# A change to a kernel

A Trainium2 kernel in raw Bass. Each change is traced through the code before it is run; then its result is given, and at the end why.

## The inputs

From the reference program:

~~~python
kernel_name = 'mk_adaln_d1_jaxref_r8_ed7e6e'
~~~

The reference program's inputs, by name, type and shape:

~~~text
L0_attn_x: float32 [16, 512, 128]
L0_attn_norm_g: float32 [128]
L0_attn_norm_b: float32 [128]
L0_attn_f_Win: float32 [512, 128]
L0_attn_f_convw: float32 [256, 1, 4]
L0_attn_f_convb: float32 [256]
L0_attn_f_Wx: float32 [40, 256]
L0_attn_f_Wdt: float32 [256, 8]
L0_attn_f_bdt: float32 [256]
L0_attn_f_Alog: float32 [256, 16]
L0_attn_f_D: float32 [256]
L0_attn_f_Wout: float32 [128, 256]
L0_attn_b_Win: float32 [512, 128]
L0_attn_b_convw: float32 [256, 1, 4]
L0_attn_b_convb: float32 [256]
L0_attn_b_Wx: float32 [40, 256]
L0_attn_b_Wdt: float32 [256, 8]
L0_attn_b_bdt: float32 [256]
L0_attn_b_Alog: float32 [256, 16]
L0_attn_b_D: float32 [256]
L0_attn_b_Wout: float32 [128, 256]
L0_ffn_gate_w: float32 [128, 8]
L0_ffn_ew1: float32 [8, 128, 256]
L0_ffn_ew2: float32 [8, 128, 256]
L0_ffn_ew3: float32 [8, 256, 128]
L0_ffn_sw1: float32 [128, 256]
L0_ffn_sw2: float32 [128, 256]
L0_ffn_sw3: float32 [256, 128]
L0_c: float32 [16, 128]
L0_wmod: float32 [128, 768]
~~~

## The kernel

This version passes the check below. Parts that the changes do not touch are left out, as marked.

~~~python
import concourse.bass as bass
from concourse import mybir
from contextlib import ExitStack
NB, T, D = 16, 512, 128
P = 128
NT = T // P
E = 2 * D
NH = E // P
N = 16
R = 8
TAPS = 4
NX = 8
NE = NX + 1
HID = 2 * D
EPS = 1e-5
STEPS = 2 * N
PAD = TAPS - 1
KINDS = 6
U, XD, DT, Z = 0, 2, 3, 5
PREP = 7
PIECES = 1 + 2 * PREP + NH
POSTB, PROJ, H2T, GATE, DOWN = 0, 2, 3, 4, 5
PREP_SLOT = (19, 0)
# ... lines 24 to 29 stand in the diff
DOWN_SLOTS = [slot for slot in range(10, 31) if slot not in (12, 13, 23)]
def piece(d, kind, half=0):
    return 1 + PREP * d + kind + half
def xn_piece(b):
    return 0 if isinstance(b, int) and b == 0 else PIECES * b - NH
def post_piece(b, half):
    no_xn = 1 if isinstance(b, int) and b == NB - 1 else 0
    return PIECES * b + PIECES - 1 + half - no_xn
def up_at(slot):
    return UP_SLOTS.index(slot) if slot in UP_SLOTS else None
def down_at(slot):
    return divmod(DOWN_SLOTS.index(slot), 2) if slot in DOWN_SLOTS else None
ORDER = [NX] + list(range(NX))
def adaln_mamba_moe(nc, t, out):
# ... lines 44 to 46 left out
    with ctx:
# ... lines 48 to 51 left out
        def sem(name):
            return ctx.enter_context(nc.semaphore(name))
        ident = sb("ident", [P, P])
        iota8 = sb("iota8", [P, NX])
        wdt_nat = [sb(f"wdt_nat{d}", [P, NH, R]) for d in range(2)]
        convw = [sb(f"convw{d}", [P, NH, TAPS]) for d in range(2)]
        convb = [sb(f"convb{d}", [P, NH]) for d in range(2)]
        bdt = [sb(f"bdt{d}", [P, NH]) for d in range(2)]
        skip = [sb(f"skip{d}", [P, NH]) for d in range(2)]
        alog = [sb(f"alog{d}", [P, NH, N]) for d in range(2)]
        aneg = [sb(f"aneg{d}", [P, NH, N]) for d in range(2)]
        wcT = [sb(f"wcT{d}", [D, NH, TAPS, P]) for d in range(2)]
        wzT = [sb(f"wzT{d}", [D, NH, P]) for d in range(2)]
        wxT = [sb(f"wxT{d}", [P, NH, R + 2 * N]) for d in range(2)]
        wdtT = [sb(f"wdtT{d}", [R, NH, P]) for d in range(2)]
        wout_both = sb("woutT", [P, 2, NH, D])
        woutT = [wout_both[:, d, :, :] for d in range(2)]
        norm = sb("norm", [P, 2])
# ... lines 70 to 72 left out
        w3 = sb("w3", [P, NE, 2, D])
# ... lines 74 to 76 left out
        cT = sb("cT", [D, NB])
        gsgn = sb("gsgn", [NB, 2, D])
        gabs = sb("gabs", [NB, 2, D])
        modA = sb("modA", [P, 3, D])
# ... lines 81 to 91 left out
        z1 = sb("z1", [P, NT, D])
        xn = sb("xn", [P, NT, D])
        xnT = sb("xnT", [D, T + 2 * PAD])
# ... lines 95 to 97 left out
        diag = sb("diag", [P, 2, NH, P])
        th = sb("th", [P, 4, T])
        u = [sb(f"u{d}", [P, NH, T]) for d in range(2)]
        zs = [sb(f"zs{d}", [P, NH, T]) for d in range(2)]
        xd = sb("xd", [R + 2 * N, T])
        xb = sb("xb", [P, NH, T])
        ab = sb("ab", [P, NH, T])
        dt_ = [sb(f"dt{d}", [P, NH, T]) for d in range(2)]
        v = [sb(f"v{d}", [P, NH, T]) for d in range(2)]
        bb = sb("bb", [P, 2, 2, T])
        bt = sb("bt", [P, 2, NH, T])
# ... lines 109 to 122 left out
        win_tap = [part(bt[:, :, :, :], P, d * NH * TAPS * D, [NH, TAPS, D]) for d in range(2)]
        win_nat = [part(g_[:, :, :, :], P, d * 4 * D, [4, D]) for d in range(2)]
        wx_nat = [part(g_[:, :, :, :], R + 2 * N, 8 * D + d * E, [E]) for d in range(2)]
        wout_nat = [part(g_[:, :, :, :], D, 12 * D + d * E, [E]) for d in range(2)]
        wmod = part(acc[0][:, :, :, :], D, 0, [KINDS * D])
        mod = part(acc[1][:, :, :, :], NB, 0, [KINDS, D])
# ... lines 129 to 153 left out
        psA = ps("psA", [P, NH * T])
        psY = ps("psY", [P, NT * E])
        psP = ps("psP", [P, T])
        F0 = ps("F0", [P, T])
        F1 = ps("F1", [P, T])
# ... lines 159 to 179 stand in the diff
        h1_s = sem("h1_s")
        hx_s = sem("hx_s")
        hxK_s = sem("hxK_s")
        wg_s = sem("wg_s")
        pP_full = sem("pP_full")
        pP_free = sem("pP_free")
        xh_s = sem("xh_s")
        th_s = sem("th_s")
        sp_s = sem("sp_s")
        dt_s = sem("dt_s")
        v_s = sem("v_s")
        brow_out = sem("brow_out")
        bb_in = [sem(f"bb_in{k}") for k in range(2)]
        cb_in = [sem(f"cb_in{k}") for k in range(2)]
        bt_s = sem("bt_s")
# ... lines 195 to 213 left out
        act_s = sem("act_s")
        facc_s = sem("facc_s")
        gw_s = sem("gw_s")
        wts_s = sem("wts_s")
        o_s = sem("o_s")
# ... lines 219 to 225 stand in the diff
        def wait(eng, s, value):
            if not (isinstance(value, int) and value <= 0):
                eng.wait_ge(s, value)
        def passes(eng, body):
            body(0, True, False, False)
            body(1, True, True, False)
            for b in range(2, NB - 1):
                body(b, True, True, False)
            body(NB - 1, True, True, True)
            body(NB, False, True, True)
# ... lines 236 to 242 stand in the diff
                for d in range(2):
# ... lines 244 to 260 stand in the diff
                    (w2[:, 0:NX, :], t["ew2"].rearrange("e d h -> d e h")),
                    (w3[:, 0:NX, :, :], t["ew3"].rearrange("e (k p) d -> p e k d", p=P)),
                    (w1[:, NX, :], t["sw1"]),
# ... lines 264 to 278 stand in the diff
                sp.wait_ge(pP_free, PIECES * b + piece(d, XD) + 1)
                sp.dma_start(bc_dram[d], xd[R:R + 2 * N, :]).then_inc(brow_out, 16)
            def rows_in(b, d, pair):
                used = 2 * (N * b + N * d // 2 + pair - 1)
                if pair == 0:
                    sp.wait_ge(brow_out, 16 * (2 * b + d + 1))
                wait(sp, bt_s, used)
                src = bc_dram[d, 2 * pair:2 * pair + 2, :].rearrange("n t -> (n t)").unsqueeze(0)
                sp.dma_start(bb[:, pair % 2, :, :].rearrange("p n t -> p (n t)"), src.broadcast_to([P, 2 * T]))\
                    .then_inc(bb_in[pair % 2], 16)
                wait(sp, g_s, 2 * used)
# ... lines 290 to 296 stand in the diff
            def body(b, scan, ffn, last):
                for slot in range(STEPS):
                    if scan and slot == PREP_SLOT[1] + XD_AT + 1:
                        rows_out(b, 1)
                    if scan and not last and slot == PREP_SLOT[0] + XD_AT + 1:
                        rows_out(b + 1, 0)
                    if slot % 2 == 0:
                        step = slot + 4
                        if scan and step < STEPS:
# ... lines 306 to 310 left out
                    if scan and slot == X2_SLOT:
                        wait(sp, wg_s, b)
                        row = mod_dram[bass.ds(b, 1), 2 * D:3 * D].broadcast_to([P, D])
                        sp.dma_start(modG[:, :], row).then_inc(modG_in, 16)
                    if slot == 0 and not (isinstance(b, int) and b < 2):
                        store(b - 2)
            def early(b, scan, ffn, last):
                if ffn:
                    fb = b - 1
                    wait(sp, o_s, 2 * fb)
                    row = mod_dram[bass.ds(fb, 1), 5 * D:6 * D].broadcast_to([P, D])
                    sp.dma_start(modF[:, :], row).then_inc(modF_in, 16)
# ... lines 323 to 335 left out
        def _(pool):
# ... lines 337 to 349 left out
            def bmul(step, d, n):
                wait(pool, h_s, NH * (step - 1))
                if n == 0:
                    pool.wait_ge(v_s, bmul.unit)
                if n % 2 == 0:
                    pool.wait_ge(bb_in[n // 2 % 2], 64 * bmul.unit + 16 * (n // 4) - 48)
                g.tensor_tensor(bt[:, n % 2, :, :], v[d][:, :, :],
                                bb[:, n // 2 % 2, n % 2, :].unsqueeze(1).broadcast_to([P, NH, T]),
                                ALU.mult).then_inc(bt_s, 1)
# ... lines 359 to 365 left out
            def norms(b, slot):
                if slot == RSTD_SLOT:
                    if isinstance(b, int) and b == 0:
                        pool.wait_ge(const_ok, CONSTS)
                    pool.wait_ge(lnA, 16 * b + 8)
                    wait(pool, zA, 8 * b)
                    moments(stat, rstd, rstdA, 8 * b)
                if slot == H1_SLOT:
                    pool.wait_ge(zA, 8 * b + 4)
                    pool.wait_ge(modA_in, 16 * b + 16)
                    wait(pool, pP_full, xn_piece(b - 1) + 1)
                    g.tensor_tensor(xn[:, :, :], z1[:, :, :], over_tiles(modA[:, 1, :]), ALU.mult).then_inc(h1_s, 1)
                    pool.wait_ge(h1_s, 2 * b + 1)
                    g.tensor_tensor(z1[:, :, :], xn[:, :, :], over_tiles(modA[:, 0, :]), ALU.add).then_inc(h1_s, 1)
                if slot == HX_SLOT:
                    wait(pool, hxK_s, b)
                    g.tensor_tensor(hx[:, :, :], z1[:, :, :], over_tiles(modA[:, 2, :]), ALU.mult).then_inc(hx_s, 1)
                if slot == HX_SLOT + 2:
                    pool.wait_ge(hx_s, 2 * b + 1)
                    g.tensor_tensor(hx[:, :, :], hx[:, :, :], x[:, :, :], ALU.add).then_inc(hx_s, 1)
                if slot == RSTD2_SLOT:
                    pool.wait_ge(lnA, 16 * b + 16)
                    moments(stat, rstd, rstdA, 8 * b + 4)
# ... lines 389 to 414 left out
            def ffn_side(fb, slot):
                if slot == GATE_SLOT + 2:
                    pool.wait_ge(ge_s, fb + 1)
                    g.tensor_tensor(gs[:, :], ge[:, :], ones[:, :], ALU.add).then_inc(gw_s, 1)
# ... lines 419 to 432 left out
            def gated_weights(b):
                pool.wait_ge(modG_in, 16 * b + 16)
                wait(pool, F2_full, (DOWN + NE) * (b - 1) + PROJ + 1)
                g.tensor_tensor(wg[:, :, :, :].rearrange("p a k d -> p (a k) d"),
                                wout_both[:, :, :, :].rearrange("p a k d -> p (a k) d"),
                                over_tiles(modG[:, :]), ALU.mult).then_inc(wg_s, 1)
            def side(b, slot, prep_b, prep_f, post_f):
                if post_f and slot == WG_SLOT:
                    gated_weights(b)
                if prep_f is not None:
                    norms(prep_f, slot)
                    if slot == PREP_SLOT[0] + DT_AT + 3:
                        make_dt(prep_f, 0)
                    if slot == PREP_SLOT[0] + V_AT:
                        make_v(prep_f, 0)
                if prep_b and slot == PREP_SLOT[1] + DT_AT + 3:
# ... lines 449 to 458 stand in the diff
                        nxt = slot + 1
                        if nxt < STEPS:
                            bmul.unit = 2 * b + 1 + nxt // N
                            bmul(STEPS * b + nxt, nxt // N, nxt % N)
                        elif not last:
                            bmul.unit = 2 * b + 3
                            bmul(STEPS * b + nxt, 0, 0)
                    if slot == 0 and not (isinstance(b, int) and b < 2):
                        output(b - 2)
                    if scan:
                        side(b, slot, True, None if last else b + 1, True)
                    if ffn:
                        ffn_side(b - 1, slot)
            passes(pool, body)
            output(NB - 1)
# ... lines 474 to 500 stand in the diff
                for half in range(NH):
                    wait(act_e, g_s, NH * (step - 1) + half + 1)
                    s.activation(psA[:, half * T:half * T + T], dt_[d][:, half, :], ACT.Exp,
                                 scale=aneg[d][:, half, n:n + 1]).then_inc(a_s, 1)
            def keep_y(b, d):
                act_e.wait_ge(y_s, STEPS * b + N * (d + 1))
                wait(act_e, F2_full, (DOWN + NE) * (b - 1) + PROJ + 1)
                for half in range(NH):
                    s.activation(yg[d][:, half, :], psY[:, half * T:half * T + T], ACT.Copy).then_inc(acc_s, 1)
            def take(b, pos):
                act_e.wait_ge(pP_full, PIECES * b + pos + 1)
            def silu(b, d, kind, half):
                at = (0 if kind == U else 2) + half
                take(b, piece(d, kind, half))
                if kind == U:
                    s.activation(psP[:, :], psP[:, :], ACT.Identity, scale=0.5,
                                 bias=convb[d][:, half:half + 1]).then_inc(xh_s, 1)
                    act_e.wait_ge(xh_s, 4 * b + 2 * d + half + 1)
                s.activation(th[:, at, :], psP[:, :], ACT.Tanh).then_inc(th_s, 1)
            def prep(b, d, k):
                if k - U_AT in (1, 4):
                    silu(b, d, U, (k - U_AT) // 3)
                if k == XD_AT:
                    take(b, piece(d, XD))
                    wait(act_e, brow_out, 16 * (2 * b + d))
                    s.activation(xd[:, :], psP[0:R + 2 * N, :], ACT.Copy).then_inc(pP_free, 1)
                if k - DT_AT in (0, 1):
# ... lines 528 to 530 left out
                    wait(act_e, dt_s, 2 * b + d)
                    s.activation(ab[:, half, :], psP[:, :], ACT.Abs, bias=bdt[d][:, half:half + 1]).then_inc(sp_s, 1)
                    s.activation(xb[:, half, :], psP[:, :], ACT.Relu,
                                 bias=bdt[d][:, half:half + 1]).then_inc(pP_free, 1)
# ... lines 535 to 538 left out
            def ln1p(b, d):
                act_e.wait_ge(sp_s, 5 * (2 * b + d) + 4)
                s.activation(ab[:, :, :], ab[:, :, :], ACT.Ln, bias=1.0).then_inc(sp_s, 1)
                s.preload_act_table(ACT.Exp)
            def normalize(dst, x_, stat_, rstd_, sig):
                for i in range(NT):
                    s.activation(dst[:, i, :], x_[:, i, :], ACT.Identity, scale=rstd_[:, i:i + 1],
                                 bias=stat_[:, i, 4:5]).then_inc(sig, 1)
            def norms(b, slot):
                if slot == Z1_SLOT:
                    act_e.wait_ge(rstdA, 8 * b + 4)
                    wait(act_e, hx_s, 2 * b)
                    normalize(z1, x, stat, rstd, zA)
                if slot == XNORM_SLOT:
                    act_e.wait_ge(rstdA, 8 * b + 8)
                    normalize(xn, z1, stat, rstd, zA)
            def side(b, slot, prep_b, prep_f):
                if prep_f is not None:
                    norms(prep_f, slot)
                    if slot == XN_SLOT:
                        act_e.wait_ge(pP_full, xn_piece(prep_f) + 1)
                        s.activation(xnT[:, PAD:PAD + T], psP[:, :], ACT.Identity, scale=norm[:, 0:1],
                                     bias=norm[:, 1:2]).then_inc(pP_free, 1)
                    prep(prep_f, 0, slot - PREP_SLOT[0])
                if prep_b:
                    prep(b, 1, slot - PREP_SLOT[1])
            def expert_turns(fb, k):
                if k is not None:
                    at = 2 * NE * fb + k
                    act_e.wait_ge(F0_full, at + 1)
                    wait(act_e, pf_s, at - 1)
                    s.activation(tf[:, k % 2, :], F0[:, :], ACT.Tanh, scale=0.5).then_inc(tf_s, 1)
                    act_e.wait_ge(F1_full, at + 1)
                    wait(act_e, act_s, at - 2)
                    s.activation(gf[:, k % 3, :], F1[:, :], ACT.Copy).then_inc(F1_free, 1)
            def ffn_side(fb, slot):
                if slot == LN3_SLOT + 1:
                    act_e.wait_ge(rstdF_s, 4 * fb + 4)
                    wait(act_e, F2_full, (DOWN + NE) * fb)
                    normalize(zF, x2, statF, rstdF, zF_s)
                if slot == H2T_SLOT:
                    act_e.wait_ge(F2_full, (DOWN + NE) * fb + H2T + 1)
                    act_e.wait_ge(modF_in, 32 * fb + 32)
                    s.activation(h2T[:, :], F2[:, :], ACT.Identity, scale=modC[:, 1:2], bias=modC[:, 0:1])\
                        .then_inc(F2_free, 1)
                if slot == GATE_SLOT + 1:
                    act_e.wait_ge(gate_s, GATES * fb + GATE_D)
                    s.activation(ge[:, :], gd[:, :], ACT.Exp).then_inc(ge_s, 1)
                if down_at(slot) == (0, 1):
# ... lines 588 to 599 stand in the diff
                    if slot == 0 and ffn:
                        keep_y(b - 1, 1)
                    if slot == N and scan:
                        keep_y(b, 0)
                    if ffn:
                        expert_turns(b - 1, up_at(slot - 1))
                    if scan and nxt < STEPS:
                        exps(STEPS * b + nxt, b, nxt // N, nxt % N)
                    elif scan and not last:
                        exps(STEPS * b + nxt, b + 1, 0, 0)
                    if scan and not last and slot == PREP_SLOT[0] + LN1P_AT:
                        ln1p(b + 1, 0)
                    if scan and slot == PREP_SLOT[1] + LN1P_AT:
                        ln1p(b, 1)
                    if scan:
                        if slot == X2_SLOT + 2:
                            wait(act_e, F2_free, (DOWN + 1) * (b - 1) + PROJ + 1)
                            act_e.wait_ge(hx_s, 2 * b + 2)
                            s.activation(hxK[:, :, :], hx[:, :, :], ACT.Copy).then_inc(hxK_s, 1)
                    if ffn:
# ... lines 620 to 625 stand in the diff
            w = nc.vector
            w.memset(xnT[:, 0:PAD], 0.0).then_inc(const_ok, 1)
# ... lines 628 to 660 stand in the diff
                for half in range(NH):
                    dve.wait_ge(a_s, NH * step + half + 1)
                    ah = psA[:, half * T:half * T + T][:, order]
                    w.tensor_tensor_scan(ah, ah, bt[:, n % 2, half, :][:, order], 0.0, ALU.mult, ALU.add)\
                        .then_inc(h_s, 1)
            def read_out(step, b, d, n, half):
# ... lines 667 to 671 left out
                w.tensor_tensor(g_[:, n % 2, half, :], psA[:, half * T:half * T + T], cb[:, n // 2 % 2, n % 2, :],
                                ALU.mult).then_inc(g_s, 1)
# ... lines 674 to 680 left out
            def norms(b, slot):
                if slot == STAT_SLOT:
                    dve.wait_ge(x_in, 16 * b + 16)
                    wait(dve, rstdA, 8 * b)
                    statistics(x, st, stat, lnA, 16 * b)
                if slot == STAT2_SLOT:
                    dve.wait_ge(h1_s, 2 * b + 2)
                    statistics(z1, st, stat, lnA, 16 * b + 8)
            def silu(b, d, kind, half):
# ... lines 690 to 695 left out
                dst = (u if kind == U else zs)[d][:, half, :]
# ... lines 697 to 748 left out
            def expert_sum(fb, slot):
                down = down_at(slot)
                if down and down[0] and down[1]:
# ... lines 752 to 757 left out
                    for i in range(NT):
                        w.scalar_tensor_tensor(facc[:, i, :], F2[:, i * D:i * D + D],
                                               wts[:, i, ORDER[e]:ORDER[e] + 1], facc[:, i, :],
                                               ALU.mult, ALU.add).then_inc(facc_s, 1)
# ... lines 762 to 776 left out
                if slot == GATE_SLOT + 3:
                    gate_weights(fb)
            def side(b, slot, prep_b, prep_f, post_f):
                if prep_f is not None:
                    norms(prep_f, slot)
# ... lines 782 to 789 stand in the diff
                    step = STEPS * b + slot
# ... lines 791 to 796 stand in the diff
                        read_out(step, b, slot // N, slot % N, 1)
                    if scan_:
                        side(b, slot, True, None if last else b + 1, True)
                    if ffn:
# ... lines 801 to 804 left out
            passes(dve, body)
        @block.tensor
        def _(pe):
            m = nc.tensor
            pe.wait_ge(ident_ok, 2)
# ... lines 810 to 838 stand in the diff
                for half in range(NH):
                    pe.wait_ge(g_s, NH * step + half + 1)
                    for i in range(NT):
                        last = m.matmul(psY[:, half * T + i * P:half * T + i * P + P],
                                        g_[:, n % 2, half, i * P:i * P + P], ident[:, :], is_transpose=True,
                                        start=(n == 0 and i == 0), stop=(n == N - 1),
                                        skip_group_check=True)
                last.then_inc(y_s, 1)
            def prep(b, d, k):
                def open_piece(kind, half=0):
                    wait(pe, pP_free, PIECES * b + piece(d, kind, half))
                if k - U_AT in (0, 1, 3, 4):
# ... lines 851 to 853 left out
                    for j in (2, 3) if late else (0, 1):
                        lo = j if d == 0 else 2 * PAD - j
                        last = m.matmul(psP[:, :], wcT[d][:, half, j, :], xnT[:, lo:lo + T],
                                        start=(j == 0), stop=(j == TAPS - 1))
                    if late:
                        last.then_inc(pP_full, 1)
                    return
                if k == XD_AT:
                    open_piece(XD)
                    for half in range(NH):
                        last = m.matmul(psP[0:R + 2 * N, :], wxT[d][:, half, :], u[d][:, half, :],
                                        start=(half == 0), stop=(half == NH - 1))
                    last.then_inc(pP_full, 1)
# ... lines 867 to 873 left out
            def skip_and_turn(bank, d, half):
                m.matmul(bank[:, :], diag[:, d, half, :], u[d][:, half, :], start=True, stop=False)
                for i in range(NT):
                    last = m.matmul(bank[:, i * P:i * P + P], acc[d][:, half, i, :], ident[:, :],
                                    start=False, stop=(i == NT - 1))
                return last
            def side(b, slot, prep_b, prep_f, post_f):
                if post_f and slot in (POST_F_SLOT, POST_F_SLOT + 1):
                    half = slot - POST_F_SLOT
                    pe.wait_ge(acc_s, 4 * b + 2)
                    wait(pe, pP_free, post_piece(b, half))
                    skip_and_turn(psP, 0, half).then_inc(pP_full, 1)
                if prep_f is not None:
                    if slot == XN_SLOT:
                        pe.wait_ge(zA, 8 * prep_f + 8)
                        wait(pe, pP_free, xn_piece(prep_f))
                        for i in range(NT):
                            last = m.transpose(psP[:, i * P:i * P + P], xn[:, i, :], ident[:, :])
                        last.then_inc(pP_full, 1)
                    prep(prep_f, 0, slot - PREP_SLOT[0])
                if prep_b:
                    prep(b, 1, slot - PREP_SLOT[1])
            def ffn_side(fb, slot):
                free = (DOWN + 1) * fb
                if slot - POSTB_SLOT in (0, 1):
                    half = slot - POSTB_SLOT
                    if half == 0:
                        pe.wait_ge(acc_s, 4 * fb + 4)
                        wait(pe, facc_s, NX * NT * fb)
                    else:
                        pe.wait_ge(F2_free, free + POSTB + half)
                    skip_and_turn(F2, 1, half).then_inc(F2_full, 1)
# ... lines 906 to 911 stand in the diff
                        last = m.transpose(F2[:, i * P:i * P + P], zF[:, i, :], ident[:, :])
                    last.then_inc(F2_full, 1)
                k = up_at(slot)
                if k is not None:
                    x_, half = ORDER[k // 2], k % 2
# ... lines 917 to 925 left out
            def ffn_late(fb, slot):
                free = (DOWN + 1) * fb
                if slot - PROJ_SLOT in (0, 1):
                    if slot == PROJ_SLOT:
                        pe.wait_ge(pP_free, post_piece(fb, NH))
                        pe.wait_ge(F2_free, free + PROJ)
                        pe.wait_ge(wg_s, fb + 1)
                    for i in (0, 1) if slot == PROJ_SLOT else (2, 3):
                        for k in range(2 * NH):
                            last = m.matmul(F2[:, i * D:i * D + D], yg[k // NH][:, k % NH, i * P:i * P + P],
                                            wg[:, k // NH, k % NH, :], start=(k == 0), stop=(k == 2 * NH - 1))
                    if slot == PROJ_SLOT + 1:
                        last.then_inc(F2_full, 1)
                if slot == GATE_SLOT:
                    pe.wait_ge(F2_free, free + GATE)
                    for i in range(NT):
                        last = m.matmul(F2[:, i * NX:(i + 1) * NX], h2T[:, i * P:i * P + P], gate_w[:, :],
                                        start=True, stop=True)
                    last.then_inc(F2_full, 1)
                down = down_at(slot)
                if down:
# ... lines 947 to 952 left out
                            pe.wait_ge(facc_s, NX * NT * fb + NT * (e - 1))
                    for i in (2 * part, 2 * part + 1):
                        for half in range(2):
                            last = m.matmul(F2[:, i * D:i * D + D], act[:, e % 3, half, i * P:i * P + P],
# ... lines 957 to 964 stand in the diff
                    if slot > 0 and scan_:
                        sum_y(step - 1, 4 * b + 2 * ((slot - 1) // N), (slot - 1) % N)
                    elif slot == 0 and ffn:
                        sum_y(step - 1, 4 * b - 2, N - 1)
# ... lines 969 to 1000 left out
~~~

## The check

Each version is built for the chip and then run in the instruction-level simulator with its race detector on. The run must end, and the outputs must be finite and agree with the reference within bounds. A version can fail by a data race, a semaphore race, a deadlock, NaN or inf, wrong values, a read of memory that it has not written, or a refusal by the build. The simulator fills memory that was never written with NaN and refuses most reads of bytes that still belong to an earlier tile. The race detector takes semaphore waits and drains, with what follows from them, as order. Queue order serves between TensorE's matmuls and transposes, except in the row-tile case below; on another engine it does not order a compute instruction's write after an earlier compute instruction's read, whatever the distance. It also counts as data races, when nothing orders them, two engines on one PSUM bank and 32-partition quadrant, reads included; two matmuls from different row tiles of one tiling mode into one bank and quadrant; and two Pool instructions in which different Q7 cores both read or both write the same 16 partitions, the cores being counted from each operand's start partition. A wait on an engine's compute instruction covers its earlier compute instructions. Most reads of SBUF or PSUM bytes last written under another tensor's name are refused, padding included.

## Change 1, to the kernel above

~~~diff
--- before.py
+++ after.py
@@ -24,6 +24,7 @@
 U_AT, XD_AT, DT_AT, LN1P_AT, Z_AT, V_AT = 0, 6, 7, 9, 10, 11
 STAT_SLOT, RSTD_SLOT, Z1_SLOT, H1_SLOT, STAT2_SLOT, RSTD2_SLOT, XNORM_SLOT, XN_SLOT = 8, 9, 10, 12, 13, 14, 15, 16
 HX_SLOT, WG_SLOT = 21, 25
+HALVE_SLOT = 13
 POST_F_SLOT = 17
 POSTB_SLOT, PROJ_SLOT, X2_SLOT, LN3_SLOT, H2T_SLOT, GATE_SLOT = 1, 3, 4, 4, 6, 7
 UP_SLOTS = [slot for slot in range(7, 28) if slot not in (9, 10, 22)]
@@ -159,21 +160,27 @@
         F2 = ps("F2", [P, T])
         bc_dram = nc.dram_tensor("bc_rows", (2, 2 * N, T), f32, kind="Internal").ap()
         mod_dram = nc.dram_tensor("mod_table", (NB, KINDS * D), f32, kind="Internal").ap()
-        loaded = sem("loaded")
+        w_in = [sem(f"w_in{d}") for d in range(2)]
+        small_in = sem("small_in")
+        ffn_in = sem("ffn_in")
         diag_ok = sem("diag_ok")
         c_loaded = sem("c_loaded")
+        wmod_in = sem("wmod_in")
         const_ok = sem("const_ok")
         ident_ok = sem("ident_ok")
         taps_ok = sem("taps_ok")
         wt_tr = sem("wt_tr")
         wt_ev = sem("wt_ev")
+        a_exp = sem("a_exp")
         halved = sem("halved")
+        w3_half = sem("w3_half")
         c_step = sem("c_step")
         mod_mm = sem("mod_mm")
         mod_v = sem("mod_v")
         mod_out = sem("mod_out")
         x_in = sem("x_in")
         modA_in = sem("modA_in")
+        ga_in = sem("ga_in")
         lnA = sem("lnA")
         rstdA = sem("rstdA")
         zA = sem("zA")
@@ -219,7 +226,7 @@
         out_d = sem("out_d")
         GATES = 14
         GATE_D = 12
-        LOADS = 16 * 27
+        LARGE, SMALL, FFN_LOADS = 16 * 5, 16 * 10, 16 * 7
         MOD_STEPS = 12
         CONSTS = 7
         block = ctx.enter_context(nc.Block())
@@ -236,7 +243,7 @@
         @block.sync
         def _(sp):
             sp.dma_start(c_nat[:, :], t["c"]).then_inc(c_loaded, 16)
-            sp.dma_start(wmod[:, :], t["wmod"]).then_inc(c_loaded, 16)
+            sp.dma_start(wmod[:, :], t["wmod"]).then_inc(wmod_in, 16)
             sp.dma_start(x[:, :, :], t["x"][0:1].rearrange("a (k p) d -> p (a k) d", p=P)).then_inc(x_in, 16)
             small = nc.allow_non_contiguous_dma(reason="small weight columns")
             with small:
@@ -244,17 +251,34 @@
                     w = t["fb"[d]]
                     for dst, src in (
                         (win_nat[d][:, :, :], w["Win"].rearrange("(k p) d -> p k d", p=P)),
+                        (convw[d][:, :, :], w["convw"].rearrange("(k p) a j -> p k (a j)", p=P)),
                         (wx_nat[d][:, :], w["Wx"]),
                         (wdt_nat[d][:, :, :], w["Wdt"].rearrange("(k p) r -> p k r", p=P)),
                         (wout_nat[d][:, :], w["Wout"]),
-                        (convw[d][:, :, :], w["convw"].rearrange("(k p) a j -> p k (a j)", p=P)),
+                    ):
+                        sp.dma_start(dst, src).then_inc(w_in[d], 16)
+                sp.wait_ge(mod_v, 2)
+                sp.dma_start(mod_dram[:, 0:2 * D], mod[:, 0:2, :].rearrange("b k d -> b (k d)")).then_inc(mod_out, 16)
+                for d in range(2):
+                    w = t["fb"[d]]
+                    for dst, src in (
                         (convb[d][:, :], w["convb"].rearrange("(k p) -> p k", p=P)),
                         (bdt[d][:, :], w["bdt"].rearrange("(k p) -> p k", p=P)),
-                        (skip[d][:, :], w["D"].rearrange("(k p) -> p k", p=P)),
+                    ):
+                        sp.dma_start(dst, src).then_inc(small_in, 16)
+                sp.wait_ge(mod_out, 16)
+                sp.dma_start(modA[:, 0:2, :].rearrange("p k d -> p (k d)"),
+                             mod_dram[0:1, 0:2 * D].broadcast_to([P, 2 * D])).then_inc(modA_in, 16)
+                for d in range(2):
+                    w = t["fb"[d]]
+                    for dst, src in (
                         (alog[d][:, :, :], w["Alog"].rearrange("(k p) n -> p k n", p=P)),
                         (norm[:, d:d + 1], t["norm_g" if d == 0 else "norm_b"].rearrange("(p a) -> p a", a=1)),
+                        (skip[d][:, :], w["D"].rearrange("(k p) -> p k", p=P)),
                     ):
-                        sp.dma_start(dst, src).then_inc(loaded, 16)
+                        sp.dma_start(dst, src).then_inc(small_in, 16)
+                sp.wait_ge(mod_v, MOD_STEPS)
+                sp.dma_start(mod_dram[:, 2 * D:], mod[:, 2:, :].rearrange("b k d -> b (k d)")).then_inc(mod_out, 16)
                 for dst, src in (
                     (gate_w[:, :], t["gate_w"]),
                     (w1[:, 0:NX, :], t["ew1"].rearrange("e d h -> d e h")),
@@ -264,15 +288,13 @@
                     (w2[:, NX, :], t["sw2"]),
                     (w3[:, NX, :, :], t["sw3"].rearrange("(k p) d -> p k d", p=P)),
                 ):
-                    sp.dma_start(dst, src).then_inc(loaded, 16)
-            sp.wait_ge(mod_v, MOD_STEPS)
-            sp.dma_start(mod_dram, mod[:, :, :].rearrange("b k d -> b (k d)")).then_inc(mod_out, 16)
-            sp.wait_ge(mod_out, 16)
+                    sp.dma_start(dst, src).then_inc(ffn_in, 16)
+            sp.wait_ge(mod_out, 32)
+            sp.dma_start(modA[:, 2, :], mod_dram[0:1, 2 * D:3 * D].broadcast_to([P, D])).then_inc(ga_in, 16)
             def load(b):
-                wait(sp, hx_s, 2 * b)
-                if not (isinstance(b, int) and b == 0):
-                    sp.dma_start(x[:, :, :], t["x"][bass.ds(b, 1)].rearrange("a (k p) d -> p (a k) d", p=P))\
-                        .then_inc(x_in, 16)
+                sp.wait_ge(hx_s, 2 * b)
+                sp.dma_start(x[:, :, :], t["x"][bass.ds(b, 1)].rearrange("a (k p) d -> p (a k) d", p=P))\
+                    .then_inc(x_in, 16)
                 row = mod_dram[bass.ds(b, 1), 0:3 * D].broadcast_to([P, 3 * D])
                 sp.dma_start(modA[:, :, :].rearrange("p k d -> p (k d)"), row).then_inc(modA_in, 16)
             def rows_out(b, d):
@@ -290,7 +312,6 @@
                 src = bc_dram[d, N + 2 * pair:N + 2 * pair + 2, :].rearrange("n t -> (n t)").unsqueeze(0)
                 sp.dma_start(cb[:, pair % 2, :, :].rearrange("p n t -> p (n t)"), src.broadcast_to([P, 2 * T]))\
                     .then_inc(cb_in[pair % 2], 16)
-            load(0)
             rows_out(0, 0)
             rows_in(0, 0, 0)
             rows_in(0, 0, 1)
@@ -449,10 +470,14 @@
                     make_dt(b, 1)
                 if prep_b and slot == PREP_SLOT[1] + V_AT:
                     make_v(b, 1)
-            for slot in range(STEPS):
-                side(-1, slot, False, 0, False)
-            bmul.unit = 1
-            bmul(0, 0, 0)
+            norms(0, RSTD_SLOT)
+            norms(0, RSTD2_SLOT)
+            pool.wait_ge(h1_s, 2)
+            pool.wait_ge(ga_in, 16)
+            norms(0, HX_SLOT)
+            norms(0, HX_SLOT + 2)
+            pool.wait_ge(v_s, 1)
+            pool.wait_ge(bb_in[0], 16)
             def body(b, scan, ffn, last):
                 for slot in range(STEPS):
                     if scan:
@@ -474,27 +499,23 @@
         @block.scalar
         def _(act_e):
             s = nc.scalar
-            act_e.wait_ge(c_loaded, 32)
+            act_e.wait_ge(c_loaded, 16)
             s.activation(c_th[:, :], c_nat[:, :], ACT.Tanh, scale=0.5).then_inc(c_step, 1)
             act_e.wait_ge(c_step, 3)
             s.activation(cT[:, :], F0[:, 0:NB], ACT.Copy).then_inc(c_step, 1)
-            act_e.wait_ge(loaded, LOADS)
-            for d in range(2):
-                s.activation(aneg[d][:, :, :], alog[d][:, :, :], ACT.Exp).then_inc(halved, 1)
-            act_e.wait_ge(halved, 2)
-            for d in range(2):
-                s.activation(aneg[d][:, :, :], aneg[d][:, :, :], ACT.Copy, scale=-1.0).then_inc(halved, 1)
-                s.activation(convb[d][:, :], convb[d][:, :], ACT.Copy, scale=0.5).then_inc(halved, 1)
-            s.activation(w3[:, :, :, :], w3[:, :, :, :], ACT.Copy, scale=0.5).then_inc(halved, 1)
-            for d in range(2):
+            def weights_out(d, taps, rest):
                 act_e.wait_ge(wt_tr, d + 1)
-                s.activation(wcT[d][:, :, :, :], psA[:, 0:NH * TAPS * P], ACT.Copy).then_inc(wt_ev, 1)
-                s.activation(wzT[d][:, :, :], psY[:, 0:NH * P], ACT.Copy, scale=0.5).then_inc(wt_ev, 1)
-                s.activation(wxT[d][:, :, :], psY[:, 2 * P:4 * P].rearrange("p (k c) -> p k c", c=P)[:, :, 0:R + 2 * N],
+                for bank, half, n in taps:
+                    s.activation(wcT[d][:, half:half + n, :, :], bank, ACT.Copy).then_inc(wt_ev, 1)
+                z, dt_out = rest
+                s.activation(wzT[d][:, :, :], z[:, 0:NH * P], ACT.Copy, scale=0.5).then_inc(wt_ev, 1)
+                s.activation(wxT[d][:, :, :], z[:, 2 * P:4 * P].rearrange("p (k c) -> p k c", c=P)[:, :, 0:R + 2 * N],
                              ACT.Copy).then_inc(wt_ev, 1)
-                s.activation(wdtT[d][:, :, :], psY[0:R, 4 * P:6 * P], ACT.Copy).then_inc(wt_ev, 1)
-                s.activation(woutT[d][:, :, :], psY[:, 6 * P:8 * P], ACT.Copy).then_inc(wt_ev, 1)
-            act_e.wait_ge(halved, 7)
+                s.activation(wdtT[d][:, :, :], dt_out[0:R, 0:NH * P], ACT.Copy).then_inc(wt_ev, 1)
+                s.activation(woutT[d][:, :, :], dt_out[:, 2 * P:4 * P], ACT.Copy).then_inc(wt_ev, 1)
+            def halve_w3():
+                act_e.wait_ge(ffn_in, FFN_LOADS)
+                s.activation(w3[:, :, :, :], w3[:, :, :, :], ACT.Copy, scale=0.5).then_inc(w3_half, 1)
             def exps(step, b, d, n):
                 if n == 0:
                     act_e.wait_ge(dt_s, 2 * b + d + 1)
@@ -588,12 +609,47 @@
                     act_e.wait_ge(F2_full, (DOWN + NE) * fb + DOWN + 1)
                     wait(act_e, o_s, 2 * fb)
                     s.activation(facc[:, :, :], F2[:, :], ACT.Copy).then_inc(F2_free, 1)
-            for slot in range(STEPS):
-                side(-1, slot, False, 0)
-                if slot == PREP_SLOT[0] + LN1P_AT:
-                    ln1p(0, 0)
+            def first_u(bank, half):
+                act_e.wait_ge(pP_full, piece(0, U, half) + 1)
+                s.activation(th[:, half, :], bank, ACT.Tanh, scale=0.5, bias=convb[0][:, half:half + 1]).then_inc(th_s, 1)
+            def first_dt(bank, half):
+                act_e.wait_ge(pP_full, piece(0, DT, half) + 1)
+                s.activation(ab[:, half, :], bank, ACT.Abs, bias=bdt[0][:, half:half + 1]).then_inc(sp_s, 1)
+            def first_exp(half):
+                act_e.wait_ge(sp_s, 2 * half + 1)
+                s.activation(ab[:, half, :], ab[:, half, :], ACT.Exp, scale=-1.0).then_inc(sp_s, 1)
+            def first_z(bank, half):
+                act_e.wait_ge(pP_full, piece(0, Z, half) + 1)
+                s.activation(th[:, 2 + half, :], bank, ACT.Tanh).then_inc(th_s, 1)
+            norms(0, Z1_SLOT)
+            weights_out(0, [(psA[:, :], 0, NH)], (psY[:, 0:T], psY[:, T:2 * T]))
+            weights_out(1, [(F0[:, :], 0, 1), (F1[:, :], 1, 1)], (psP, F2))
+            act_e.wait_ge(small_in, SMALL)
+            for d in range(2):
+                s.activation(convb[d][:, :], convb[d][:, :], ACT.Copy, scale=0.5).then_inc(halved, 1)
+            norms(0, XNORM_SLOT)
+            act_e.wait_ge(pP_full, xn_piece(0) + 1)
+            s.activation(xnT[:, PAD:PAD + T], psP[:, :], ACT.Identity, scale=norm[:, 0:1], bias=norm[:, 1:2])\
+                .then_inc(pP_free, 1)
+            for d in range(2):
+                s.activation(aneg[d][:, :, :], alog[d][:, :, :], ACT.Exp).then_inc(a_exp, 1)
+            act_e.wait_ge(a_exp, 2)
+            for d in range(2):
+                s.activation(aneg[d][:, :, :], aneg[d][:, :, :], ACT.Copy, scale=-1.0).then_inc(halved, 1)
+            act_e.wait_ge(halved, 4)
+            first_u(F0[:, :], 0)
+            first_u(F1[:, :], 1)
+            act_e.wait_ge(pP_full, piece(0, XD) + 1)
+            s.activation(xd[:, :], psA[0:R + 2 * N, 0:T], ACT.Copy).then_inc(pP_free, 1)
+            first_dt(psA[:, T:2 * T], 0)
+            first_exp(0)
+            first_dt(psY[:, 0:T], 1)
+            first_exp(1)
+            ln1p(0, 0)
+            exps(0, 0, 0, 0)
+            first_z(F2[:, :], 0)
+            first_z(psP[:, :], 1)
             act_e.wait_ge(const_ok, CONSTS)
-            exps(0, 0, 0, 0)
             def body(b, scan, ffn, last):
                 for slot in range(STEPS):
                     nxt = slot + 1
@@ -620,6 +676,8 @@
                         ffn_side(b - 1, slot)
                     if scan:
                         side(b, slot, True, None if last else b + 1)
+                    if b == 0 and slot == HALVE_SLOT:
+                        halve_w3()
             passes(act_e, body)
         @block.vector
         def _(dve):
@@ -628,33 +686,35 @@
             w.memset(xnT[:, PAD + T:], 0.0).then_inc(const_ok, 1)
             dve.wait_ge(c_step, 1)
             w.scalar_tensor_tensor(c_silu[:, :], c_th[:, :], 1.0, c_nat[:, :], ALU.add, ALU.mult).then_inc(c_step, 1)
-            dve.wait_ge(mod_mm, 1)
-            for k in range(KINDS):
-                src = (F0, F1)[k // 4][0:NB, (k % 4) * D:(k % 4) * D + D]
-                w.tensor_scalar(mod[:, k, :], src, 0.5, 1.0 if k % 3 == 1 else 0.0, ALU.mult, ALU.add)\
-                    .then_inc(mod_v, 1)
-            dve.wait_ge(mod_v, KINDS)
-            gates = mod[:, 2:6:3, :]
-            w.tensor_scalar(gsgn[:, :, :], gates, 0.0, 2.0, ALU.is_ge, ALU.mult).then_inc(mod_v, 1)
-            w.scalar_tensor_tensor(gabs[:, :, :], gates, -1.0, gates, ALU.mult, ALU.max).then_inc(mod_v, 1)
-            dve.wait_ge(mod_v, KINDS + 2)
-            w.tensor_scalar(gabs[:, :, :], gabs[:, :, :], 0.25, None, ALU.max).then_inc(mod_v, 1)
-            w.tensor_scalar(gsgn[:, :, :], gsgn[:, :, :], -1.0, None, ALU.add).then_inc(mod_v, 1)
-            dve.wait_ge(mod_v, KINDS + 4)
-            for k in range(2):
-                w.tensor_tensor(mod[:, 2 + 3 * k, :], gsgn[:, k, :], gabs[:, k, :], ALU.mult).then_inc(mod_v, 1)
-            dve.wait_ge(loaded, LOADS)
-            for d in range(2):
+            def mod_rows(kinds):
+                for k in kinds:
+                    src = (F0, F1)[k // 4][0:NB, (k % 4) * D:(k % 4) * D + D]
+                    w.tensor_scalar(mod[:, k, :], src, 0.5, 1.0 if k % 3 == 1 else 0.0, ALU.mult, ALU.add)\
+                        .then_inc(mod_v, 1)
+            def gate_rows():
+                dve.wait_ge(mod_v, KINDS)
+                gates = mod[:, 2:6:3, :]
+                w.tensor_scalar(gsgn[:, :, :], gates, 0.0, 2.0, ALU.is_ge, ALU.mult).then_inc(mod_v, 1)
+                w.scalar_tensor_tensor(gabs[:, :, :], gates, -1.0, gates, ALU.mult, ALU.max).then_inc(mod_v, 1)
+                dve.wait_ge(mod_v, KINDS + 2)
+                w.tensor_scalar(gabs[:, :, :], gabs[:, :, :], 0.25, None, ALU.max).then_inc(mod_v, 1)
+                w.tensor_scalar(gsgn[:, :, :], gsgn[:, :, :], -1.0, None, ALU.add).then_inc(mod_v, 1)
+                dve.wait_ge(mod_v, KINDS + 4)
+                for k in range(2):
+                    w.tensor_tensor(mod[:, 2 + 3 * k, :], gsgn[:, k, :], gabs[:, k, :], ALU.mult).then_inc(mod_v, 1)
+            def taps(d):
+                dve.wait_ge(w_in[d], LARGE)
                 for half in range(NH):
                     for j in range(TAPS):
                         w.tensor_scalar(win_tap[d][:, half, j, :], win_nat[d][:, half, :],
                                         convw[d][:, half, j:j + 1], None, ALU.mult).then_inc(taps_ok, 1)
-            dve.wait_ge(ident_ok, 2)
-            for d in range(2):
-                for half in range(NH):
-                    w.tensor_scalar(diag[:, d, half, :], ident[:, :], skip[d][:, half:half + 1], None, ALU.mult)\
-                        .then_inc(diag_ok, 1)
-            dve.wait_ge(mod_v, MOD_STEPS)
+            def diagonals():
+                dve.wait_ge(ident_ok, 2)
+                dve.wait_ge(small_in, SMALL)
+                for d in range(2):
+                    for half in range(NH):
+                        w.tensor_scalar(diag[:, d, half, :], ident[:, :], skip[d][:, half:half + 1], None, ALU.mult)\
+                            .then_inc(diag_ok, 1)
             def scan(step, d, n):
                 order = slice(None) if d == 0 else slice(None, None, -1)
                 dve.wait_ge(bt_s, step + 1)
@@ -782,8 +842,53 @@
                     prep(prep_f, 0, slot - PREP_SLOT[0])
                 if prep_b:
                     prep(b, 1, slot - PREP_SLOT[1])
-            for slot in range(STEPS):
-                side(-1, slot, False, 0, False)
+            def first_u(bank, half):
+                dve.wait_ge(halved, 4)
+                dve.wait_ge(pP_full, piece(0, U, half) + 1)
+                w.tensor_scalar(u[0][:, half, :], bank, 0.5, convb[0][:, half:half + 1], ALU.mult, ALU.add)\
+                    .then_inc(xh_s, 1)
+                dve.wait_ge(th_s, half + 1)
+                dve.wait_ge(xh_s, half + 1)
+                w.scalar_tensor_tensor(u[0][:, half, :], th[:, half, :], 1.0, u[0][:, half, :], ALU.add, ALU.mult)\
+                    .then_inc(pP_free, 1)
+            def first_dt(bank, half):
+                dve.wait_ge(pP_full, piece(0, DT, half) + 1)
+                w.tensor_scalar(xb[:, half, :], bank, bdt[0][:, half:half + 1], 0.0, ALU.add, ALU.max)\
+                    .then_inc(pP_free, 1)
+            def first_z(bank, half):
+                dve.wait_ge(th_s, 2 + half + 1)
+                w.scalar_tensor_tensor(zs[0][:, half, :], th[:, 2 + half, :], 1.0, bank, ALU.add, ALU.mult)\
+                    .then_inc(pP_free, 1)
+            norms(0, STAT_SLOT)
+            dve.wait_ge(mod_mm, 1)
+            mod_rows((0, 1))
+            taps(0)
+            dve.wait_ge(mod_mm, 2)
+            mod_rows((2, 3, 4, 5))
+            taps(1)
+            dve.wait_ge(zA, 4)
+            dve.wait_ge(modA_in, 16)
+            w.tensor_tensor(xn[:, :, :], z1[:, :, :], modA[:, 1, :].unsqueeze(1).broadcast_to([P, NT, D]), ALU.mult)\
+                .then_inc(h1_s, 1)
+            dve.wait_ge(h1_s, 1)
+            w.tensor_tensor(z1[:, :, :], xn[:, :, :], modA[:, 0, :].unsqueeze(1).broadcast_to([P, NT, D]), ALU.add)\
+                .then_inc(h1_s, 1)
+            norms(0, STAT2_SLOT)
+            gate_rows()
+            diagonals()
+            first_u(F0[:, :], 0)
+            first_u(F1[:, :], 1)
+            first_dt(psA[:, T:2 * T], 0)
+            first_dt(psY[:, 0:T], 1)
+            dve.wait_ge(sp_s, 5)
+            dve.wait_ge(pP_free, piece(0, DT, 1) + 1)
+            w.tensor_tensor(dt_[0][:, :, :], xb[:, :, :], ab[:, :, :], ALU.add).then_inc(dt_s, 1)
+            dve.wait_ge(dt_s, 1)
+            w.tensor_tensor(v[0][:, :, :], u[0][:, :, :], dt_[0][:, :, :], ALU.mult).then_inc(v_s, 1)
+            dve.wait_ge(v_s, 1)
+            dve.wait_ge(bb_in[0], 16)
+            w.tensor_tensor(bt[:, 0, :, :], v[0][:, :, :], bb[:, 0, 0, :].unsqueeze(1).broadcast_to([P, NH, T]),
+                            ALU.mult).then_inc(bt_s, 1)
             dve.wait_ge(const_ok, CONSTS)
             def body(b, scan_, ffn, last):
                 for slot in range(STEPS):
@@ -791,6 +896,9 @@
                     if scan_:
                         scan(step, slot // N, slot % N)
                         read_out(step, b, slot // N, slot % N, 0)
+                    if b == 0 and slot == 0:
+                        first_z(F2[:, :], 0)
+                        first_z(psP[:, :], 1)
                     if ffn:
                         expert_silu(b - 1, slot)
                     if scan_:
@@ -810,29 +918,26 @@
             pe.wait_ge(c_step, 2)
             m.transpose(F0[:, 0:NB], c_silu[:, :], ident[0:NB, 0:NB]).then_inc(c_step, 1)
             pe.wait_ge(c_step, 4)
-            m.matmul(F0[0:NB, :], cT[:, :], wmod[:, 0:T], start=True, stop=True)
+            pe.wait_ge(wmod_in, 16)
+            m.matmul(F0[0:NB, :], cT[:, :], wmod[:, 0:T], start=True, stop=True).then_inc(mod_mm, 1)
             m.matmul(F1[0:NB, 0:2 * D], cT[:, :], wmod[:, T:KINDS * D], start=True, stop=True).then_inc(mod_mm, 1)
-            pe.wait_ge(loaded, LOADS)
-            for d in range(2):
+            def weights_in(d, tap_banks, z, dt_out):
                 pe.wait_ge(taps_ok, NH * TAPS * (d + 1))
-                if d:
-                    pe.wait_ge(wt_ev, 5)
+                pe.wait_ge(w_in[d], LARGE)
                 for half in range(NH):
                     for j in range(TAPS):
-                        col = (half * TAPS + j) * P
-                        m.transpose(psA[:, col:col + P], win_tap[d][:, half, j, :], ident[:, :])
-                    m.transpose(psY[:, half * P:half * P + P], win_nat[d][:, NH + half, :], ident[:, :])
+                        m.transpose(tap_banks[half][:, j * P:j * P + P], win_tap[d][:, half, j, :], ident[:, :])
+                    m.transpose(z[:, half * P:half * P + P], win_nat[d][:, NH + half, :], ident[:, :])
                     k = R + 2 * N
-                    m.transpose(psY[:, (2 + half) * P:(2 + half) * P + k], wx_nat[d][:, half * P:half * P + P],
+                    m.transpose(z[:, (2 + half) * P:(2 + half) * P + k], wx_nat[d][:, half * P:half * P + P],
                                 ident[0:k, 0:k])
-                    m.transpose(psY[0:R, (4 + half) * P:(5 + half) * P], wdt_nat[d][:, half, :], ident[:, :])
-                    last = m.transpose(psY[:, (6 + half) * P:(7 + half) * P], wout_nat[d][:, half * P:half * P + P],
+                    m.transpose(dt_out[0:R, half * P:(1 + half) * P], wdt_nat[d][:, half, :], ident[:, :])
+                    last = m.transpose(dt_out[:, (2 + half) * P:(3 + half) * P], wout_nat[d][:, half * P:half * P + P],
                                        ident[:, :])
                 last.then_inc(wt_tr, 1)
+            weights_in(0, (psA[:, 0:T], psA[:, T:2 * T]), psY[:, 0:T], psY[:, T:2 * T])
             pe.wait_ge(mod_v, KINDS)
-            pe.wait_ge(diag_ok, 2 * NH)
-            pe.wait_ge(wt_ev, 10)
-            pe.wait_ge(halved, 7)
+            weights_in(1, (F0[:, :], F1[:, :]), psP, F2)
             def sum_y(step, kept, n):
                 if n == 0:
                     wait(pe, acc_s, kept)
@@ -906,6 +1011,9 @@
             def expert_up(fb, slot):
                 free = (DOWN + 1) * fb
                 if slot == H2T_SLOT:
+                    if fb == 0:
+                        pe.wait_ge(ffn_in, FFN_LOADS)
+                        pe.wait_ge(w3_half, 1)
                     pe.wait_ge(zF_s, NT * fb + NT)
                     pe.wait_ge(F2_free, free + H2T)
                     for i in range(NT):
@@ -957,8 +1065,30 @@
                                             w3[:, ORDER[e], half, :], start=(half == 0), stop=(half == 1))
                     if part == 1:
                         last.then_inc(F2_full, 1)
-            for slot in range(STEPS):
-                side(-1, slot, False, 0, False)
+            def first_u(bank, half):
+                for j in range(TAPS):
+                    last = m.matmul(bank, wcT[0][:, half, j, :], xnT[:, j:j + T], start=(j == 0), stop=(j == TAPS - 1))
+                last.then_inc(pP_full, 1)
+            pe.wait_ge(zA, 8)
+            pe.wait_ge(wt_ev, 11)
+            for i in range(NT):
+                last = m.transpose(psP[:, i * P:i * P + P], xn[:, i, :], ident[:, :])
+            last.then_inc(pP_full, 1)
+            pe.wait_ge(pP_free, 1)
+            pe.wait_ge(const_ok, 2)
+            first_u(F0[:, :], 0)
+            first_u(F1[:, :], 1)
+            pe.wait_ge(pP_free, piece(0, XD))
+            for half in range(NH):
+                last = m.matmul(psA[0:R + 2 * N, 0:T], wxT[0][:, half, :], u[0][:, half, :],
+                                start=(half == 0), stop=(half == NH - 1))
+            last.then_inc(pP_full, 1)
+            pe.wait_ge(pP_free, piece(0, DT))
+            m.matmul(psA[:, T:2 * T], wdtT[0][:, 0, :], xd[0:R, :], start=True, stop=True).then_inc(pP_full, 1)
+            m.matmul(psY[:, 0:T], wdtT[0][:, 1, :], xd[0:R, :], start=True, stop=True).then_inc(pP_full, 1)
+            m.matmul(F2[:, :], wzT[0][:, 0, :], xnT[:, PAD:PAD + T], start=True, stop=True).then_inc(pP_full, 1)
+            m.matmul(psP[:, :], wzT[0][:, 1, :], xnT[:, PAD:PAD + T], start=True, stop=True).then_inc(pP_full, 1)
+            pe.wait_ge(diag_ok, 2 * NH)
             def body(b, scan_, ffn, last):
                 for slot in range(STEPS):
                     step = STEPS * b + slot
~~~

### Trace

1. The hunks, in order.
 - Constants: HALVE_SLOT = 13.
 - Semaphores: `loaded` is split into w_in[0..1], small_in and ffn_in; wmod_in, a_exp, w3_half and ga_in are new. LARGE=80, SMALL=160, FFN_LOADS=112.
 - Sync: loads are reordered, the mod table is stored in two parts (mod_out 16, 32), modA is loaded in two parts (modA_in 16, ga_in 16), and load(0) is gone.
 - Pool: the warm-up slot loop is replaced by norms calls and two waits; bmul(0,0,0) moves to VectorE.
 - ScalarE: weights_out, halve_w3 in body 0 slot 13, and a straight-line first prep on F0, F1, psA, psY, F2, psP.
 - VectorE: mod_rows, taps, gate_rows, diagonals, first prep, and first_z inside body 0 slot 0.
 - TensorE: weights_in on two bank sets, an FFN wait at H2T, and a straight-line first prep.

2. Load counts. w_in[d] gets win, convw, wx, wdt, wout: 5 x 16 = 80 = LARGE. small_in gets 2 x (convb, bdt) + 2 x (alog, norm, skip) = 10 x 16 = 160. ffn_in covers gate_w, ew1, ew2, ew3, sw1, sw2, sw3: 7 x 16 = 112. The old 27 was 2 x 10 + 7, so every load is kept. Each wait asks for the full total, so mixed DMAs on one semaphore are harmless.

3. Mod path. TensorE increments mod_mm after the F0 matmul and again after F1. VectorE waits 1 and reads F0 for kinds 0,1; mod_v becomes 2. Is F0 free of TensorE meanwhile? The next F0 write is weights_in(1), after `pe.wait_ge(mod_v, KINDS)`. mod_rows(2..5) raises mod_v to 6, with k=4,5 in F1. VectorE runs taps(0) before mod_rows((2,3,4,5)) and taps(1) after it; weights_in(0) needs only taps_ok 8. No cycle. Sync waits mod_v 2, stores 0:2D, then mod_v 12 (gate_rows), then 2D onward. gate_rows writes mod kinds 2 and 5, not 0 and 1, so the first store is disjoint. Does `mod_v >= 2` meet only the first two increments? VectorE instructions complete in order, and the check says a wait covers earlier ones.

4. Overlays. wmod lies in acc[0], mod in acc[1], win_tap in bt, win_nat/wx_nat/wout_nat in g_. The new VectorE bt write comes at the end of the first prep. win_tap in bt is read by TensorE transposes; wt_tr 2, then wt_ev 11 through ScalarE, then TensorE pP_full, so VectorE's wait on pP_full covers these reads. g_ is written by read_out much later. acc[1] (mod) is read by the stores; its first writer, Pool or another engine, is left out, but mod_out 32 precedes the ga load, and Pool waits ga_in 16. acc[0], holding wmod, was read by matmuls before mod_mm 2. `part` shares the tensor through its AP, so names do not change.

5. norms(0, ...) on ScalarE and Pool. Pool RSTD_SLOT: waits `const_ok, CONSTS` for b=0, then lnA 8 and moments. Who supplies const_ok = 7? VectorE memsets of xnT give 2; the rest sit in lines left out on Pool, and the old code had this same call. VectorE norms(0, STAT_SLOT) waits x_in 16, rstdA 0. ScalarE norms(0, Z1_SLOT) waits rstdA 4, zA to 4. VectorE waits zA 4 and modA_in 16, writes xn and z1 (h1_s 1, 2), then STAT2 waits h1_s 2; Pool RSTD2 waits lnA 16 and moments go to rstdA 8; ScalarE XNORM waits rstdA 8, writes xn. xn's earlier read by VectorE completed before h1_s 2. zA 8. TensorE waits it.

6. Does later modA_in counting agree? Pool H1 for b=1 waits modA_in 32; sync's first load(1) raises 16 to 32. load waits hx_s 2b: for b=1, 2, both hx writes done. The row load overwrites modA[0:2], read by VectorE's warm-up; hx_s 2 follows Pool's h1_s 2 wait, which covers both reads. x_in: block 0 gives 16, load(1) gives 32. Pool's HX reads z1 after h1_s 2. Later z1 writes wait hx_s.

7. wt_ev count. For d=0: one tap copy + z, x, dt, out = 5. For d=1: two taps + 4 = 6. Total 11 matches `wt_ev, 11`. The psP transposes for d=1 read out before TensorE reuses psP for xn, since 11 is waited. dt_out[0:R, ...] writes only 8 partitions of columns 0:2P; `dt_out[0:R, 0:NH*P]` reads the same. z columns 2P..4P, 40 of each 128, are read with `[:, :, 0:R+2N]`. Written. psY[:, T:2T] for d=0 is T=512 wide, one bank. Shapes for `wcT[d][:, half:half+n, :, :]`: one bank of 512 against 1 x 4 x 128; same total, a form the old 4-D copy also used.

8. PSUM conflicts during weights: ScalarE reads psA/psY for d=0 while TensorE writes F0, F1, psP, F2. Different banks. F0 was read by ScalarE for cT before c_step 4. F1's mod matmul readers are closed by mod_v 6.

9. pP numbering. xn=0; pieces 1,2=U; XD=3; DT=4,5; Z=6,7. TensorE issues xn, U0, U1, XD, DT0, DT1, Z0, Z1, matching pP_full 1..8. pP_free: xn 1 (ScalarE), U 2,3 (VectorE), XD 4 (ScalarE), DT 5,6 (VectorE), Z 7,8 (VectorE). The XD matmul waits pP_free 3: ScalarE 1, VectorE two; unique. DT waits 4. PIECES = 1+14+2 = 17; steady pieces for d=1 start at 8. Consistent: prep(0,1) waits pP_free 8, satisfied by first_z in body 0 slot 0.

10. th_s and xh_s. first_u on ScalarE increments th_s 1, 2, then Z gives 3, 4; VectorE xh_s 1, 2. In steady state ScalarE waits xh_s `4*b+2*d+half+1` = 3 for d=1. Good. first_u: ScalarE reads bank F0 for tanh while VectorE reads F0 for 0.5*bank + convb. VectorE waits `pP_full, piece+1` and ScalarE waits the same value. Does anything order the two reads? VectorE waits halved 4, reached after ScalarE's aneg, before ScalarE's first_u; ScalarE's first_u waits only pP_full and halved 4. VectorE's th_s wait comes after its tensor_scalar. So ScalarE's ACT.Tanh read of F0 and VectorE's tensor_scalar read of F0 are unordered, both on all 128 partitions of one bank. The Trainium skill's PSUM page states that ScalarE-read with VectorE-read of one bank and quadrant raises PSUM_COLLISION; the check counts reads too.

11. The same pattern in first_dt: ScalarE Abs reads psA[:, T:2T], VectorE tensor_scalar reads it, both gated only by pP_full 5. sp_s is not waited by VectorE before its read. For the second half, psY the same. first_z differs: VectorE waits th_s 3 first, after ScalarE's Tanh, so that closes. Passing-code contrast: the printed steady silu U rewrites psP and then waits xh_s; steady DT reads psP twice on ScalarE alone.

12. Could anything fail earlier with certainty? sp_s: Abs 1, Exp 2, Abs 3, Exp 4; ln1p waits 4, gives 5; VectorE waits 5. first_exp waits 1 and 3; fine. The initial b=0 wait `sp_s 5*(2b+d)+4` for d=1 is 9: count from 5 plus 4. Pool waits v_s 1 and bb_in[0] 16, which VectorE and sync supply; rows_out(0,0) waits pP_free 4. No cycle: HALVE_SLOT 13 in body 0 precedes the H2T wait in body 1.

13. Weighing. The F0 read pair in first_u is simultaneous by construction: both engines wake on the same pP_full value 2 with no wait between them, likewise F1, psA and psY. Deadlock, counts and overlays close on the printed waits. Forecast: the race detector reports a PSUM bank conflict between ScalarE and VectorE on F0 in the first prep.

Verdict before the run: it fails with a data race (chance of passing: 8 in 100).

### Result

The version failed with a data race.

~~~text
PsumBankConflict: PSUM bank conflict (core 0): Activation READ(F0) and the earlier DVE READ(F0) both use PSUM bank 5, partitions 0-31, and nothing orders them: the earlier instruction is DVE instruction #56 and engine Activation is only synchronized with DVE instructions through #45.
Prior Instruction I-10298 : DVE TensorScalarPtr wait:S[pP_full]>=2 out=[dt.float32@u0_set:[[1024, 128], [1, 512]]] in=[dt.float32@F0_set:[[512, 128], [1, 512]], 0.5, dt.float32@convb0_set:[[2, 128], [1, 1]]] op0=AluOpType.mult reverse0=False op1=AluOpType.add reverse1=False apply_transpose=False is_tensor_scalar_addr=False is_scalar_tensor_tensor=False is_tensor_tensor_scan=False negate_second_output=False  update:S[xh_s]++1
Current Instruction I-4878 : ACT Activation wait:S[pP_full]>=2 out=[dt.float32@th_set:[[2048, 128], [1, 512]]] in=[dt.float32@F0_set:[[512, 128], [1, 512]], dt.float32@convb0_set:[[2, 128], [1, 1]], 0.5, 0] func=ActivationFunctionType.Tanh  update:S[th_s]++1
~~~

## Trying a fix

Steps 10 and 11 found it: Activation I-4878 and DVE I-10298, instruction #56, both read F0, bank 5, on pP_full>=2; Activation knows DVE only through #45. VectorE's reads need to follow th_s and sp_s. Separately, Pool's next bt_s increment must follow VectorE's.

~~~diff
--- before.py
+++ after.py
@@ -478,4 +478,5 @@
             norms(0, HX_SLOT + 2)
             pool.wait_ge(v_s, 1)
+            pool.wait_ge(bt_s, 1)
             pool.wait_ge(bb_in[0], 16)
             def body(b, scan, ffn, last):
@@ -846,7 +847,7 @@
                 dve.wait_ge(halved, 4)
                 dve.wait_ge(pP_full, piece(0, U, half) + 1)
+                dve.wait_ge(th_s, half + 1)
                 w.tensor_scalar(u[0][:, half, :], bank, 0.5, convb[0][:, half:half + 1], ALU.mult, ALU.add)\
                     .then_inc(xh_s, 1)
-                dve.wait_ge(th_s, half + 1)
                 dve.wait_ge(xh_s, half + 1)
                 w.scalar_tensor_tensor(u[0][:, half, :], th[:, half, :], 1.0, u[0][:, half, :], ALU.add, ALU.mult)\
@@ -854,4 +855,5 @@
             def first_dt(bank, half):
                 dve.wait_ge(pP_full, piece(0, DT, half) + 1)
+                dve.wait_ge(sp_s, 2 * half + 1)
                 w.tensor_scalar(xb[:, half, :], bank, bdt[0][:, half:half + 1], 0.0, ALU.add, ALU.max)\
                     .then_inc(pP_free, 1)
~~~

Tanh raises th_s to half + 1 and Abs raises sp_s to 2 * half + 1 without waiting for these VectorE reads, so the pairs become ordered without a cycle. The bt_s wait stops Pool's step 1 product from satisfying scan's first wait before VectorE's product is done. No count changes. Left-out lines and later first uses of the split loads remain the risk, but the printed orders close. Chance of passing: 80 in 100.

The patched version passed the check.

The run confirms the patched version as a whole; it was not run on a chip. No run tested the `sp_s` or `bt_s` hunk alone. The patch cures the fault, giving up the overlap of VectorE's reads with Tanh and Abs, and that of Pool's step 1 product with VectorE's first `bt` product. "VectorE's reads need to follow th_s and sp_s" is too strong: for F0 and F1, Tanh could wait for `xh_s` instead. Pool's `v_s` wait is now redundant.

## Why change 1 failed

The rule, in the check and in the Trainium skill's PSUM page, is that accesses by two engines to one bank and quadrant conflict, reads included, when nothing keeps them apart.

Before the change, ScalarE rewrote `psP`, waited for its own `xh_s` and then ran Tanh on it; the VectorE side of that path is left out.

A chip is harmed too when the two reads overlap in time: the page reports PSUM_COLLISION and wrong data for ScalarE-read against VectorE-read.

The trace in hindsight. Step 10 decided it. Step 11's pairs on `psA` and `psY` are right by the code, but no run reported them; the patched version orders them by `sp_s`.

Step 13 is false in "Deadlock, counts and overlays close on the printed waits". `bt_s` was not counted. After `v_s` 1 and `bb_in[0]` 16, Pool runs `bmul` for step 1 with no wait on VectorE's first `bt` write, so either increment can meet the scan's wait `step + 1` = 1. Pool's increment is ordered neither after that wait nor after VectorE's increment, so by the code it races. The patched version adds a `bt_s` 1 wait on Pool, but no run reported this race. The same step's "simultaneous by construction" is too strong: the reads are unordered, so they may overlap but need not.

Steps 4 and 5 rested partly on left-out lines, for the first writers of `acc`, for the body of `part` and for `const_ok`. Step 1 miscounts Pool's new waits: `h1_s`, `ga_in`, `v_s` and `bb_in[0]` make four, not two. Step 3's "weights_in(0) needs only taps_ok 8" leaves out its wait on `w_in[0]`, which `taps(0)` also waits for, so no cycle follows.

To carry over. When two engines use one PSUM bank and 32-partition quadrant, check that waits, direct or through other engines, order the two accesses even if both only read; a shared wait on the producing matmul orders neither against the other.
